# Multi-head latent attention gated by a routed LoRA branch, plus residual

A Trainium2 kernel in raw Bass, and a series of changes to it. Each change is traced through the code, then its result is given.

A prologue over eight 128-token tiles normalises `x`, projects it, and builds latents, rotary keys and query inputs; eight iterations of 32 steps then compute scores, softmax, products with the latents and the output. PE does all matmuls and transposes, ACT makes rounded high parts and exponentials, and DVE and Pool subtract to form the low parts, so that most products run on split operands. Weight absorption, query, merge and output work are fillers that alternate between two PSUM banks through `rBank`, in the order that `RING` counts. Each engine has its own queue, and every order between engines comes from a semaphore count such as `s_full`, `s_drained`, `s_qkl` or `s_ql`. Pool also waits on its own semaphores between instructions that cover different partition ranges.

## The inputs

The reference program's inputs, by name, type and shape:

~~~text
L0_attn_x: float32 [2, 512, 512]
L0_attn_wq_a: float32 [192, 512]
L0_attn_q_norm_w: float32 [192]
L0_attn_wq_b: float32 [6144, 192]
L0_attn_wkv_a: float32 [128, 512]
L0_attn_kv_norm_w: float32 [64]
L0_attn_wkv_b: float32 [8192, 64]
L0_attn_wo: float32 [512, 4096]
L0_ffn_W_base: float32 [512, 512]
L0_ffn_b_base: float32 [512]
L0_ffn_W_router: float32 [8, 512]
L0_ffn_lora_A: float32 [8, 16, 512]
L0_ffn_lora_B: float32 [8, 512, 16]
~~~

## The kernel

This version passes the check below. Parts that the changes do not touch are left out, as marked.

~~~python
import concourse.bass as bass
from concourse import mybir
from contextlib import ExitStack
f32 = mybir.dt.float32
f32r = mybir.dt.float32r
f16 = mybir.dt.float16
bf16 = mybir.dt.bfloat16
u32 = mybir.dt.uint32
ALU = mybir.AluOpType
ACT = mybir.ActivationFunctionType
AX = mybir.AxisListType
P = 128
B, S, D = 2, 512, 512
NT = B * S // P
KD = D // P
NH, NOPE, ROPE, VD = 32, 128, 64, 128
QL, KL = 192, 64
NE, R = 8, 16
EPS_LN, EPS_RMS = 1e-5, 1e-6
LORA_SCALE = 32.0 / 16.0
NQ = S // P
GT = 2
HP = 2
NP = NH // HP
GP = 2
NI = NP // GP
UPI = GP * B * HP
NU = NI * UPI
SPI = UPI * NQ
NN = NU * NQ
OPI = GP * B
NO = NI * OPI
C1 = QL + KL + ROPE + NE * R + NE
cQ, cC, cK, cH, cL = 0, QL, QL + KL, QL + KL + ROPE, QL + KL + ROPE + NE * R
PS = 1024.0
MASKED = -1e37
CONSTS = 9
# ... lines 38 to 40 left out
WAF = wK + HP * KL
wV = 0
wO = wV + HP * KL
WMF = wO + HP * D
def fillers(it, s):
    pair, uu, qt = it * GP + s // 16, (s % 16) // 4, s % 4
    out = []
    if qt == 2 and UPI * it + s // 4 + 3 < NU:
        out.append(("q", UPI * it + s // 4 + 3))
    if uu == 0 and qt == 3 and pair + 1 < NP:
        out.append(("A", pair + 1))
    if s % 8 == 5 and OPI * it + s // 8 >= 1:
        out.append(("OT", OPI * it + s // 8 - 1))
    if s in (4, 5) and it == 0:
        out.append(("HT", s - 4))
    if s in OUT_STEPS:
        out.append(("out", NT * (it - 1) + OUT_STEPS.index(s)) if it else ("ffn", OUT_STEPS.index(s)))
    if s in M_STEPS:
        out.append(("M", GP * it + M_STEPS.index(s)))
    return out
OUT_STEPS = [7, 8, 11, 12, 15, 16, 17, 20]
M_STEPS = [24, 28]
SWAP = [i ^ 1 for i in range(32)]
START = [("A", 0), ("q", 0), ("q", 1), ("q", 2)]
DRAIN = [("OT", NO - 1)] + [("out", NT * (NI - 1) + t) for t in range(NT)]
RING = {}
for _item in START + [i for it in range(NI) for s in range(SPI) for i in fillers(it, s)] + DRAIN:
    RING[_item] = len(RING)
ORDER = list(RING)
DR = {_item: _n + 1 for _n, _item in enumerate(i for i in ORDER if i[0] != "q")}
RPI = sum(len(fillers(1, s)) for s in range(SPI))
DPI = RPI - UPI
def W(it, value, rate):
    return value if isinstance(it, int) else it * rate + (value - rate)
def attention_kernel(nc, x, w1, wb, lbt, wp, qw, kvw, bb, cosq, sinq, cosk, sink, identd, maskd, identbd,
                     iotad, out):
    ctx = ExitStack()
    with ctx:
        def sb(name, shape, dt=f32):
            return ctx.enter_context(nc.sbuf_tensor(name, shape, dt))
        def sem(name):
            return ctx.enter_context(nc.semaphore(name))
        bank = [ctx.enter_context(nc.psum_tensor(f"bank{i}", [P, 512], f32)) for i in range(8)]
# ... lines 84 to 87 left out
        CQ = sb("CQ", [P, S])
        SQ = sb("SQ", [P, S])
        CK = sb("CK", [P, NQ, ROPE])
        SK = sb("SK", [P, NQ, ROPE])
# ... lines 92 to 103 left out
        WA = [Wbuf[:, i * WAF:(i + 1) * WAF] for i in range(2)]
        WM = [Wbuf[:, 2 * WAF + i * WMF:2 * WAF + (i + 1) * WMF] for i in range(2)]
        with ExitStack() as early:
            wbh, wbl = (early.enter_context(nc.sbuf_tensor(n, [P, KD, D], f32r)) for n in ("wbh", "wbl"))
# ... lines 108 to 118 left out
        nmax = sb("nmax", [P, 8])
        sums = sb("sums", [P, 4, NQ * HP])
        rinv = sb("rinv", [P, 2, NQ * HP])
        s_x = [sem(f"x{t}") for t in range(NT)]
        s_const, s_kconst, s_wbd = sem("constants_loaded"), sem("latent_constants_loaded"), sem("wb_loaded")
# ... lines 124 to 134 left out
        s_ms = sem("mean_squares_ready")
        s_qk, s_qkh, s_qkl = sem("kcqn_psum"), sem("kcqn_high"), sem("kcqn_low")
        s_pool = sem("gpsimd_chain")
        s_ed, s_ex = sem("router_gap_ready"), sem("router_exp")
# ... lines 139 to 143 left out
        s_sw = [sem(f"q_swapped{i}") for i in range(2)]
        s_qc, s_qv, s_qa, s_qh, s_ql = sem("q_copied"), sem("q_sin"), sem("q_roped"), sem("q_high"), sem("q_low")
        s_S, s_max, s_exp = sem("scores"), sem("row_max"), sem("row_exp")
        s_T, s_ph, s_pl = sem("probsT"), sem("probsT_high"), sem("probsT_low")
# ... lines 148 to 151 left out
        def unit_of(n):
            return n // NQ
        start_ctx = ExitStack()
        def st(name, shape, dt=f32):
            return start_ctx.enter_context(nc.sbuf_tensor(name, shape, dt))
# ... lines 157 to 181 left out
        Pr = [sb(f"probs{i}", [P, S]) for i in range(4)]
        osb = [sb(f"osb{i}", [P, NQ, P]) for i in range(2)]
        OTh, OTl = sb("OTh", [P, GP, B * S], f32r), sb("OTl", [P, GP, B * S], f32r)
        Mh, Ml = sb("Mh", [P, GP, D], f32r), sb("Ml", [P, GP, D], f32r)
# ... lines 186 to 191 left out
            def load_x(t):
                if t >= 4:
                    sp.wait_ge(s_xn, t - 3)
                sp.dma_start(xin[t % 4][:, :], x_t[:, t, :]).then_inc(s_x[t], 16)
# ... lines 196 to 204 left out
            def load(it, p, pair, which):
                if which == 0:
                    sp.dma_start(WA[p % 2], wp[pair, :, 0:WAF]).then_inc(s_wa[p % 2], 16)
                else:
                    sp.dma_start(WM[p % 2], wp[pair, :, WAF:WAF + WMF]).then_inc(s_wm[p % 2], 16)
# ... lines 210 to 223 left out
            def swap(it, u):
                i = u % 2
                sp.wait_ge(s_qc, W(it, u + 1, UPI))
                sp.dma_start(qs[i][KL:P:2, :], q32[i][KL + 1:P:2, :]).then_inc(s_sw[i], 16)
                sp.dma_start(qs[i][KL + 1:P:2, :], q32[i][KL:P:2, :]).then_inc(s_sw[i], 16)
            def step(it, k, s):
                for kind, p in fillers(k, s):
                    if kind == "q":
                        swap(it, p)
                for kind, p in fillers(k, s - 3) if s >= 3 else ():
                    if kind in ("A", "M") and p + 2 < NP:
                        sp.wait_ge(s_drained, W(it, DR[kind, p], DPI))
                        if kind == "A":
                            sp.wait_ge(s_wr, W(it, p + 1, GP))
                        nxt = p + 2 if isinstance(it, int) else sp.snap(it * GP + (p + 2 - GP * k))
                        load(it, p, nxt, 0 if kind == "A" else 1)
# ... lines 240 to 254 left out
        def _(pe):
            pe.wait_ge(s_id, 16)
            three = ((0, 0), (0, 1), (1, 0))
            def x_transposes(t):
                pe.wait_ge(s_xn, t + 1)
                if t >= 2:
                    pe.wait_ge(s_xl, t - 1)
                for k in range(KD):
                    mm = pe.transpose(bank[t % 2][:, k * P:(k + 1) * P], xn[t % 2][:, k * P:(k + 1) * P], ident[:, :])
                mm.then_inc(s_xt, 1)
# ... lines 265 to 277 left out
            def key_query_transposes(t):
                if t % GT == 0:
                    g = t // GT
                    pe.wait_ge(s_kc, g + 1)
                    pe.wait_ge(s_qn, g + 1)
                    pe.wait_ge(s_qd, g + 1)
                if t >= 2:
                    pe.wait_ge(s_qkl, t - 1)
                for j, src in enumerate((kc[:, t, :], qn[:, t, 0:P], qn[:, t, P:2 * P])):
                    mm = pe.transpose(bank[4 + t % 2][:, j * P:(j + 1) * P], src, ident[:, :])
                mm.then_inc(s_qk, 1)
            def ring_slot(it, item):
                r = RING[item]
                if r >= 2:
                    kind, i = ORDER[r - 2]
                    if kind == "q":
                        pe.wait_ge(s_qc, W(it, i + 1, UPI))
                    else:
                        pe.wait_ge(s_drained, W(it, DR[kind, i], DPI))
                return rBank[r % 2]
            def absorb(it, p):
                dst = ring_slot(it, ("A", p))
                pe.wait_ge(s_wa[p % 2], W(it, 16 * (p // 2 + 1), 16 * GP // 2))
                w = WA[p % 2]
                for c in range(2):
                    for h in range(HP):
                        o = (c * HP + h) * KL
                        mm = pe.matmul(dst[:, o:o + KL], w[:, wQ + h * 256 + c * P:wQ + h * 256 + (c + 1) * P],
                                       w[:, wK + h * KL:wK + (h + 1) * KL], start=True, stop=True)
                mm.then_inc(s_full, 1)
            def query(it, u):
                p, b, h = u // 4, (u // 2) % 2, u % 2
                dst = ring_slot(it, ("q", u))
                if u % 4 == 0:
                    pe.wait_ge(s_drained, W(it, DR["A", p], DPI))
                    pe.wait_ge(s_wr, W(it, p + 1, GP))
                h_, l_ = QWh[p % 2], QWl[p % 2]
                cols = slice(b * S, (b + 1) * S)
                work = ((h_, 0, R1), (h_, 0, R2), (l_, 0, R1), (h_, 1, R3), (l_, 1, R3))
                for n, (w, c, r) in enumerate(work):
                    mm = pe.matmul(dst[:, :], w[:, c, h, :], r[:, cols], start=(n == 0), stop=(n == 4))
                mm.then_inc(s_full, 1)
            def merge(it, p):
                dst = ring_slot(it, ("M", p))
                pe.wait_ge(s_wm[p % 2], W(it, 16 * (p // 2 + 1), 16 * GP // 2))
                w = WM[p % 2]
                for h in range(HP):
                    mm = pe.matmul(dst[h * KL:(h + 1) * KL, :], w[:, wV + h * KL:wV + (h + 1) * KL],
                                   w[:, wO + h * D:wO + (h + 1) * D], start=True, stop=True)
                mm.then_inc(s_full, 1)
            def out_transposes(it, ob):
                dst = ring_slot(it, ("OT", ob))
                pe.wait_ge(s_o, W(it, ob + 1, OPI))
                for q in range(NQ):
                    mm = pe.transpose(dst[:, q * P:(q + 1) * P], osb[ob % 2][:, q, :], ident[:, :])
                mm.then_inc(s_full, 1)
# ... lines 334 to 345 left out
            def lora_transposes(it, g):
                dst = ring_slot(it, ("HT", g))
                pe.wait_ge(s_hw, 1)
                for j in range(4):
                    mm = pe.transpose(dst[:, j * P:(j + 1) * P], hw[:, 4 * g + j, :], ident[:, :])
                mm.then_inc(s_full, 1)
            def linear(it, t):
                dst = ring_slot(it, ("ffn", t))
                if t == 0:
                    pe.wait_ge(s_wbl, KD)
                    pe.wait_ge(s_drained, DR["HT", 1])
                n, tok = 0, slice(t * P, (t + 1) * P)
                for k in range(KD):
                    for a, b in three:
                        pe.matmul(dst[:, :], (xTh, xTl)[a][:, k, tok], (wbh, wbl)[b][:, k, :],
                                  start=(n == 0), stop=False)
                        n += 1
                pe.matmul(dst[:, :], hwT[:, t, :], lbT[:, :], start=False, stop=True).then_inc(s_full, 1)
            fill = {"HT": lora_transposes, "ffn": linear, "A": absorb, "q": query, "M": merge, "OT": out_transposes, "out": out_project}
            def scores(it, n):
                u, qt = unit_of(n), n % NQ
                b = (u // 2) % 2
                if qt == 0:
                    pe.wait_ge(s_ql, W(it, u + 1, UPI))
                w = (qt + 1) * P
                dst = sBank[n % 2]
                for m, (a, k) in enumerate(((qh, kTh), (qh, kTl), (ql, kTh))):
                    pe.matmul(dst[:, 0:w], a[u % 4][:, qt * P:(qt + 1) * P], k[:, b * S:b * S + w],
                              start=(m == 0), stop=False)
                pe.matmul(dst[:, w - P:w], identb[:, :], mask[:, :], start=False, stop=True).then_inc(s_S, 1)
            def transposes(it, n):
                pe.wait_ge(s_exp, W(it, n + 1, SPI))
                if n >= 2:
                    pe.wait_ge(s_pl, W(it, n - 1, SPI))
                for k in range(n % NQ + 1):
                    mm = pe.transpose(tBank[n % 2][:, k * P:(k + 1) * P], Pr[n % 4][:, k * P:(k + 1) * P], ident[:, :])
                mm.then_inc(s_T, 1)
            def times_latents(it, n):
                u, qt = unit_of(n), n % NQ
                b, h, ob = (u // 2) % 2, u % 2, u // 2
                pe.wait_ge(s_pl, W(it, n + 1, SPI))
                if h == 0 and qt == 0 and ob >= 2:
                    pe.wait_ge(s_o, W(it, ob - 1, OPI))
                dst = oBank[ob % 2][:, (qt * HP + h) * KL:(qt * HP + h + 1) * KL]
                m, last = 0, 3 * (qt + 1) - 1
                for k in range(qt + 1):
                    for a, c in ((Ph, ch), (Ph, cl), (Pl, ch)):
                        mm = pe.matmul(dst, a[n % 4][:, k * P:(k + 1) * P], c[:, b * NQ + k, :],
                                       start=(m == 0), stop=(m == last))
                        m += 1
                mm.then_inc(s_PV, 1)
            x_transposes(0)
            for t in range(NT):
                if t + 1 < NT:
                    x_transposes(t + 1)
                project(t)
                if t == 3:
                    key_query_transposes(0)
                    key_query_transposes(1)
                if t == 5:
                    key_query_transposes(2)
                    key_query_transposes(3)
                    absorb(0, 0)
                if t == 6:
                    query(0, 0)
            query(0, 1)
            for t in range(NQ, NT):
                key_query_transposes(t)
            def step(it, k, s):
                n = SPI * k + s
                transposes(it, n)
                if n + 2 < NN:
                    scores(it, n + 2)
                for kind, i in fillers(k, s):
                    fill[kind](it, i)
                if n >= 2:
                    times_latents(it, n - 2)
            pe.wait_ge(s_xl, NT)
            pe.wait_ge(s_prc, NT)
            pe.wait_ge(s_const, 16 * CONSTS)
            pe.wait_ge(s_qkl, NT)
            scores(0, 0)
            scores(0, 1)
            query(0, 2)
            for s in range(SPI):
                step(0, 0, s)
            with pe.Fori(1, NI - 1) as i:
                for s in range(SPI):
                    step(i, 1, s)
            for s in range(SPI):
                step(NI - 1, NI - 1, s)
            times_latents(0, NN - 2)
            times_latents(0, NN - 1)
            for kind, i in DRAIN:
                fill[kind](0, i)
        @block.scalar
        def _(act):
            act.dma_start(ident[:, :], identd).then_inc(s_id, 16)
            for i in range(2):
                act.dma_start(w1raw[:, 2 * i:2 * i + 2, :], w1[:, 2 * i:2 * i + 2, :]).then_inc(s_w1d[i], 16)
            def high_x(t):
                act.wait_ge(s_xt, t + 1)
                act.activation(xTh[:, :, t * P:(t + 1) * P], bank[t % 2][:, :].rearrange("p (k t) -> p k t", k=KD),
                               ACT.Copy).then_inc(s_xh, 1)
            def copy_projection(t):
                act.wait_ge(s_pr, t + 1)
                act.activation(pr[:, t, :], bank[2 + t % 2][:, 0:C1], ACT.Copy).then_inc(s_prc, 1)
            def root(t):
                act.wait_ge(s_varq, t + 1)
                act.activation(rstd[:, t:t + 1], mv[:, t, 1:2], ACT.Sqrt, bias=eps[:, 0:1]).then_inc(s_sq, 1)
            def high_w1(i):
                act.wait_ge(s_w1d[i], 16)
                act.activation(w1h[:, 2 * i:2 * i + 2, :], w1raw[:, 2 * i:2 * i + 2, :], ACT.Copy).then_inc(s_w1h, 1)
            def rms_roots(g):
                act.wait_ge(s_ms, g + 1)
                act.activation(ms[:, g * GT:(g + 1) * GT, :], ms[:, g * GT:(g + 1) * GT, :], ACT.Sqrt).then_inc(s_rms, 1)
            def copies(g):
                ts = slice(g * GT, (g + 1) * GT)
                act.wait_ge(s_cf, g + 1)
                act.activation(ch[:, ts, :], cf[:, ts, :], ACT.Copy).then_inc(s_ch, 1)
                act.wait_ge(s_qn, g + 1)
                act.activation(qn[:, ts, QL:256], qn[:, ts, P:QL], ACT.Copy).then_inc(s_qd, 1)
            def high_kq(t):
                act.wait_ge(s_qk, t + 1)
                src = bank[4 + t % 2]
                for j, dst in enumerate((kTh, R1, R3)):
                    c = act.activation(dst[:, t * P:(t + 1) * P], src[:, j * P:(j + 1) * P], ACT.Copy)
                c.then_inc(s_qkh, 1)
            def high(it, item):
                kind, i = item
                r = RING[item]
                src = rBank[r % 2]
                if kind == "A":
                    act.wait_ge(s_full, W(it, r + 1, RPI))
                    act.activation(QWh[i % 2][:, :, :, 0:KL], src[:, 0:4 * KL].rearrange("p (c h k) -> p c h k", c=2, h=2),
                                   ACT.Copy).then_inc(s_hi, 1)
                if kind == "q":
                    act.wait_ge(s_full, W(it, r + 1, RPI))
                    if i >= 2:
                        act.wait_ge(s_ql, W(it, i - 1, UPI))
                    act.activation(q32[i % 2][:, :], src[:, :], ACT.Copy).then_inc(s_qc, 1)
                if kind == "M":
                    act.wait_ge(s_full, W(it, r + 1, RPI))
                    act.activation(Mh[:, i % GP, :], src[:, :], ACT.Identity, scale=kvs[:, 0:1]).then_inc(s_hi, 1)
                if kind == "OT":
                    act.wait_ge(s_full, W(it, r + 1, RPI))
                    act.activation(OTh[:, (i // B) % GP, (i % B) * S:(i % B + 1) * S], src[:, :], ACT.Copy).then_inc(s_hi, 1)
            def high_rope_weights(it, p):
                act.wait_ge(s_wa[p % 2], W(it, 16 * (p // 2 + 1), 16 * GP // 2))
                if p >= 2:
                    act.wait_ge(s_full, W(it, RING["q", 4 * p - 5] + 1, RPI))
                act.activation(QWh[p % 2][:, :, :, KL:P],
                               WA[p % 2][:, wR:wR + 4 * ROPE].rearrange("p (c h k) -> p c h k", c=2, h=2),
                               ACT.Copy).then_inc(s_wrh, 1)
            def high_query(it, u):
                act.wait_ge(s_qa, W(it, u + 1, UPI))
                if u >= 4:
                    act.wait_ge(s_S, W(it, NQ * (u - 3), SPI))
                act.activation(qh[u % 4][:, :], q32[u % 2][:, :], ACT.Copy).then_inc(s_qh, 1)
            def exps(it, n):
                u, qt = unit_of(n), n % NQ
                w = (qt + 1) * P
                act.wait_ge(s_max, W(it, n + 1, SPI))
                act.activation(Pr[n % 4][:, 0:w], sBank[n % 2][:, 0:w], ACT.Exp, bias=nmax[:, n % 8:n % 8 + 1],
                               scale=1.0, accum_out=sums[:, (u // 2) % 4, qt * HP + u % 2:qt * HP + u % 2 + 1])\
                   .then_inc(s_exp, 1)
            def high_probs(it, n):
                w = (n % NQ + 1) * P
                act.wait_ge(s_T, W(it, n + 1, SPI))
                if n >= 4:
                    act.wait_ge(s_PV, W(it, n - 3, SPI))
                act.activation(Ph[n % 4][:, 0:w], tBank[n % 2][:, 0:w], ACT.Copy, scale=PS).then_inc(s_ph, 1)
            def high_wb(i):
                act.activation(wbh[:, 2 * i:2 * i + 2, :], wbraw[:, 2 * i:2 * i + 2, :], ACT.Copy).then_inc(s_wbh, 1)
            act.wait_ge(s_eps, 1)
            root(0)
            root(1)
            high_w1(0)
            high_x(0)
            high_w1(1)
            for t in range(NT):
                if t + 2 < NT:
                    root(t + 2)
                if t + 1 < NT:
                    high_x(t + 1)
                copy_projection(t)
                if t in (0, 1):
                    act.wait_ge(s_wbd, 16)
                    high_wb(t)
                if t % 2 == 1:
                    rms_roots(t // 2)
                if t in (2, 4, 6):
                    copies(t // 2 - 1)
                if t in (3, 5):
                    high_kq(t - 3)
                    high_kq(t - 2)
                if t == 5:
                    high_rope_weights(0, 0)
                    high(0, ("A", 0))
            copies(3)
            high_query(0, 0)
            high_kq(4)
            high_kq(5)
            high_kq(6)
            high_kq(7)
            high_query(0, 1)
            act.wait_ge(s_ed, 1)
            act.activation(eg[:, :], gap[:, :], ACT.Exp).then_inc(s_ex, 1)
            def step(it, k, s):
                n = SPI * k + s
                high_probs(it, n)
                for kind, i in fillers(k, s):
                    if kind == "A":
                        high_rope_weights(it, i)
                for item in fillers(k, s - 1) if s else ():
                    if item[0] != "q":
                        high(it, item)
                if n + 2 < NN:
                    exps(it, n + 2)
                for item in fillers(k, s):
                    if item[0] == "q":
                        high(it, item)
                if s % 4 == 3 and UPI * k + s // 4 + 2 < NU:
                    high_query(it, UPI * k + s // 4 + 2)
            exps(0, 0)
            exps(0, 1)
            for s in range(SPI):
                step(0, 0, s)
            with act.Fori(1, NI - 1) as i:
                for s in range(SPI):
                    step(i, 1, s)
            for s in range(SPI):
                step(NI - 1, NI - 1, s)
            high(0, DRAIN[0])
            for t in range(NT):
                if t >= 4:
                    act.wait_ge(s_g, t - 3)
                act.activation(Pr[t % 4][:, :], gate[:, t, :], ACT.Sigmoid).then_inc(s_sig, 1)
        @block.gpsimd
        def _(pool):
            chain = [0]
            def link(ins):
                chain[0] += 1
                ins.then_inc(s_pool, 1)
                pool.wait_ge(s_pool, chain[0])
            def rope_weights(it, p):
                pool.wait_ge(s_wrh, W(it, p + 1, GP))
                raw = WA[p % 2][:, wR:wR + 4 * ROPE].rearrange("p (c h k) -> p c h k", c=2, h=2)
                hi, lo = QWh[p % 2][:, :, :, KL:P], QWl[p % 2][:, :, :, KL:P]
                pool.tensor_tensor(lo, raw, hi.bitcast(f32), ALU.subtract).then_inc(s_wr, 1)
            def rope(it, u):
                i = u % 2
                pool.wait_ge(s_ql, W(it, u, UPI))
                if u % 4 == 3 and u // 4 + 1 < NP:
                    pool.wait_ge(s_wr, W(it, (u + 1) // 4 + 1, GP))
                pool.wait_ge(s_sw[i], W(it, 32 * ((u - 3) // 2 + 1), 32 * UPI // 2))
                pool.tensor_tensor(q32[i][KL:P, :], q32[i][KL:P, :], CQ[KL:P, :], ALU.mult)
                pool.tensor_tensor(qs[i][KL:P, :], qs[i][KL:P, :], SQ[KL:P, :], ALU.mult).then_inc(s_qv, 1)
                pool.wait_ge(s_qv, W(it, u + 1, UPI))
                pool.tensor_tensor(q32[i][KL:P, :], q32[i][KL:P, :], qs[i][KL:P, :], ALU.add).then_inc(s_qa, 1)
                low_query(it, u)
            def keys(g):
                ts, qs_ = slice(g * GT, (g + 1) * GT), slice(g * GT % NQ, g * GT % NQ + GT)
                pool.wait_ge(s_prc, (g + 1) * GT)
                xk = pr[:, ts, cK:cK + ROPE]
                xe = xk.rearrange("p t (j a) -> p t j a", a=2)
                se = SK[:, qs_, :].rearrange("p t (j a) -> p t j a", a=2)
                te = t2[:, ts, :].rearrange("p t (j a) -> p t j a", a=2)
                pool.tensor_tensor(kc[:, ts, KL:], xk, CK[:, qs_, :], ALU.mult)
                pool.tensor_tensor(te[:, :, :, 0], xe[:, :, :, 1], se[:, :, :, 0], ALU.mult)
                link(pool.tensor_tensor(te[:, :, :, 1], xe[:, :, :, 0], se[:, :, :, 1], ALU.mult))
                pool.tensor_tensor(kc[:, ts, KL:], kc[:, ts, KL:], t2[:, ts, :], ALU.add)
                pool.wait_ge(s_cf, g + 1)
                pool.tensor_tensor(kc[:, ts, 0:KL], cf[:, ts, :], kvw_s[:, :].unsqueeze(1).to_broadcast([P, GT, KL]),
                                   ALU.mult).then_inc(s_kc, 1)
                pool.wait_ge(s_ch, g + 1)
                link(pool.tensor_tensor(cl[:, ts, :], cf[:, ts, :], ch[:, ts, :], ALU.subtract))
            def low_query(it, u):
                pool.wait_ge(s_qh, W(it, u + 1, UPI))
                pool.tensor_tensor(ql[u % 4][:, :], q32[u % 2][:, :], qh[u % 4][:, :].bitcast(f32), ALU.subtract)\
                    .then_inc(s_ql, 1)
            def finish_rope(u):
                i = u % 2
                if u == 2:
                    pool.wait_ge(s_hw, 1)
                pool.wait_ge(s_qc, u + 1)
                pool.tensor_tensor(qs[i][KL:P, :], qs[i][KL:P, :], SQ[KL:P, :], ALU.mult).then_inc(s_qv, 1)
                pool.wait_ge(s_qv, u + 1)
                pool.tensor_tensor(q32[i][KL:P, :], q32[i][KL:P, :], qs[i][KL:P, :], ALU.add).then_inc(s_qa, 1)
                low_query(0, u)
            pool.memset(eps[:, :], EPS_LN).then_inc(s_eps, 1)
            pool.wait_ge(s_kconst, 16 * 4)
            link(pool.tensor_scalar(kvw_s[:, :], kvwb[:, :], float(NOPE + ROPE) ** -0.5, 1.0, ALU.mult, ALU.mult))
            for t in range(NT - 1):
                if t in (0, 1, 3, 5):
                    k = (0, 1, 3, 5).index(t)
                    pool.wait_ge(s_wbh, k // 2 + 1)
                    pool.tensor_tensor(wbl[:, k, :], wbraw[:, k, :], wbh[:, k, :].bitcast(f32), ALU.subtract)\
                        .then_inc(s_wbl, 1)
                if t in (2, 4, 6):
                    keys(t // 2 - 1)
            rope_weights(0, 0)
            finish_rope(0)
            keys(3)
            finish_rope(1)
            pool.wait_ge(s_wt, 1)
            pool.tensor_tensor(hw[:, :, :].rearrange("p t (e r) -> p (t e) r", e=NE),
                               pr[:, :, cH:cH + NE * R].rearrange("p t (e r) -> p t e r", e=NE),
                               oh[:, 0, :, :].unsqueeze(3).to_broadcast([P, NT, NE, R]), ALU.mult).then_inc(s_hw, 1)
            finish_rope(2)
            def step(it, k, s):
                for kind, i in fillers(k, s):
                    if kind == "A":
                        rope_weights(it, i)
                for kind, i in fillers(k, s - 1) if s else ():
                    if kind == "q":
                        rope(it, i)
            for s in range(SPI):
                step(0, 0, s)
            pool.wait_ge(s_full, RING["ffn", NT - 1] + 1)
            pool.memset(acc[:, :, :], 0.0).then_inc(s_acc0, 1)
            with pool.Fori(1, NI - 1) as i:
                for s in range(SPI):
                    step(i, 1, s)
            for s in range(SPI):
                step(NI - 1, NI - 1, s)
            for t in range(NT):
                pool.wait_ge(s_sig, t + 1)
                pool.tensor_tensor(gate[:, t, :], gate[:, t, :], Pr[t % 4][:, :], ALU.mult).then_inc(s_g, 1)
            for t in range(NT):
                if t == 0:
                    pool.wait_ge(s_xr, 16)
                pool.wait_ge(s_fm, t + 1)
                pool.tensor_tensor(acc[:, t, :], acc[:, t, :], xres[t], ALU.add).then_inc(s_fx, 1)
        @block.vector
        def _(dve):
            chain = [0]
            def link(ins):
                chain[0] += 1
                ins.then_inc(s_dv, 1)
                dve.wait_ge(s_dv, chain[0])
            def variance(t):
                dve.wait_ge(s_x[t], 16)
                link(dve.bn_stats(stats[:, t, :], xin[t % 4][:, :]))
                dve.bn_aggr(mv[:, t, :], stats[:, t, :]).then_inc(s_varq, 1)
            def normalise(t):
                dve.wait_ge(s_sq, t + 1)
                link(dve.reciprocal(rstd[:, t:t + 1], rstd[:, t:t + 1]))
                if t >= 2:
                    dve.wait_ge(s_xt, t - 1)
                dve.tensor_scalar(xn[t % 2][:, :], xin[t % 4][:, :], mv[:, t, 0:1], rstd[:, t:t + 1],
                                  ALU.subtract, ALU.mult).then_inc(s_xn, 1)
            def low_x(t):
                dve.wait_ge(s_xh, t + 1)
                tok = slice(t * P, (t + 1) * P)
                dve.tensor_tensor(xTl[:, :, tok], bank[t % 2][:, :].rearrange("p (k t) -> p k t", k=KD),
                                  xTh[:, :, tok].bitcast(f32), ALU.subtract).then_inc(s_xl, 1)
            def squares(t):
                dve.wait_ge(s_prc, t + 1)
                dve.tensor_tensor_reduce(qn[:, t, 0:QL], pr[:, t, cQ:cQ + QL], pr[:, t, cQ:cQ + QL], 1.0 / QL, EPS_RMS,
                                         ALU.mult, ALU.add, ms[:, t, 0:1])
                ins = dve.tensor_tensor_reduce(cf[:, t, :], pr[:, t, cC:cC + KL], pr[:, t, cC:cC + KL], 1.0 / KL, EPS_RMS,
                                               ALU.mult, ALU.add, ms[:, t, 1:2])
                if t % GT == GT - 1:
                    ins.then_inc(s_ms, 1)
            def latents(g):
                ts = slice(g * GT, (g + 1) * GT)
                dve.wait_ge(s_rms, g + 1)
                link(dve.reciprocal(ms[:, ts, :], ms[:, ts, :]))
                for t in range(g * GT, (g + 1) * GT):
                    ins = dve.tensor_scalar(cf[:, t, :], pr[:, t, cC:cC + KL], ms[:, t, 1:2], None, ALU.mult)
                ins.then_inc(s_cf, 1)
                for t in range(g * GT, (g + 1) * GT):
                    ins = dve.scalar_tensor_tensor(out=qn[:, t, 0:QL], in0=pr[:, t, cQ:cQ + QL], scalar=ms[:, t, 0:1],
                                                   in1=qwb[:, :], op0=ALU.mult, op1=ALU.mult)
                ins.then_inc(s_qn, 1)
            def low_w1(i):
                dve.wait_ge(s_w1h, i + 1)
                dve.tensor_tensor(w1l[:, 2 * i:2 * i + 2, :], w1raw[:, 2 * i:2 * i + 2, :],
                                  w1h[:, 2 * i:2 * i + 2, :].bitcast(f32), ALU.subtract).then_inc(s_w1l, 1)
            def low_kq(t):
                dve.wait_ge(s_qkh, t + 1)
                src = bank[4 + t % 2]
                c = slice(t * P, (t + 1) * P)
                dve.tensor_tensor(kTl[:, c], src[:, 0:P], kTh[:, c].bitcast(f32), ALU.subtract)
                dve.tensor_tensor(R2[:, c], src[:, P:2 * P], R1[:, c].bitcast(f32), ALU.subtract)
                dve.tensor_tensor(R3[KL:P, c], src[KL:P, 2 * P:3 * P], R3[KL:P, c].bitcast(f32), ALU.subtract)\
                   .then_inc(s_qkl, 1)
            def drain(it, item):
                kind, i = item
                r = RING[item]
                src = rBank[r % 2]
                if kind == "A":
                    dve.wait_ge(s_hi, W(it, HI[item] + 1, HPI))
                    dst = QWh[i % 2][:, :, :, 0:KL]
                    dve.tensor_tensor(QWl[i % 2][:, :, :, 0:KL], src[:, 0:4 * KL].rearrange("p (c h k) -> p c h k", c=2, h=2),
                                      dst.bitcast(f32), ALU.subtract).then_inc(s_drained, 1)
                if kind == "M":
                    dve.wait_ge(s_hi, W(it, HI[item] + 1, HPI))
                    dve.scalar_tensor_tensor(out=Ml[:, i % GP, :], in0=src[:, :], scalar=kvs[:, 0:1],
                                             in1=Mh[:, i % GP, :].bitcast(f32), op0=ALU.mult, op1=ALU.subtract)\
                       .then_inc(s_drained, 1)
                if kind == "OT":
                    dve.wait_ge(s_hi, W(it, HI[item] + 1, HPI))
                    j, c = (i // B) % GP, slice((i % B) * S, (i % B + 1) * S)
                    dve.tensor_tensor(OTl[:, j, c], src[:, :], OTh[:, j, c].bitcast(f32), ALU.subtract)\
                       .then_inc(s_drained, 1)
                if kind == "HT":
                    dve.wait_ge(s_full, r + 1)
                    dve.tensor_copy(hwT[:, 4 * i:4 * i + 4, :], src[:, :].rearrange("p (t c) -> p t c", t=4))\
                       .then_inc(s_drained, 1)
                if kind == "ffn":
                    dve.wait_ge(s_full, r + 1)
                    dve.tensor_tensor(gate[:, i, :], src[:, :], bbb[:, :], ALU.add).then_inc(s_drained, 1)
                if kind == "out":
                    t = i % NT
                    dve.wait_ge(s_full, W(it, r + 1, RPI))
                    if i == 0 or not isinstance(it, int):
                        dve.wait_ge(s_acc0, 1)
                    ins = dve.tensor_tensor(acc[:, t, :], acc[:, t, :], src[:, :], ALU.add)
                    ins.then_inc(s_drained, 1)
                    if i >= NT * (NI - 1):
                        dve.wait_ge(s_drained, DR[item])
                        dve.wait_ge(s_g, t + 1)
                        dve.tensor_tensor(acc[:, t, :], acc[:, t, :], gate[:, t, :], ALU.mult).then_inc(s_fm, 1)
            def first_rope(u):
                i, src = u % 2, rBank[RING["q", u] % 2]
                dve.wait_ge(s_full, RING["q", u] + 1)
                if u >= 2:
                    dve.wait_ge(s_ql, u - 1)
                dve.stream_shuffle(qs[i][KL:P, :], src[KL:P, :], SWAP)
                dve.tensor_tensor(q32[i][:, :], src[:, :], CQ[:, :], ALU.mult).then_inc(s_qc, 1)
            variance(0)
            variance(1)
            normalise(0)
            normalise(1)
            low_w1(0)
            low_x(0)
            low_w1(1)
            variance(2)
            for t in range(NT):
                if t + 2 < NT:
                    normalise(t + 2)
                if t + 3 < NT:
                    variance(t + 3)
                if t + 1 < NT:
                    low_x(t + 1)
                if t == 0:
                    dve.wait_ge(s_kconst, 16 * 4)
                if t in (2, 4, 6):
                    latents(t // 2 - 1)
                squares(t)
                dve.max(top[:, t, :], pr[:, t, cL:cL + NE])
                if t in (3, 5):
                    low_kq(t - 3)
                    low_kq(t - 2)
                if t == 5:
                    drain(0, START[0])
                if t == 6:
                    dve.wait_ge(s_const, 16 * CONSTS)
                    first_rope(0)
            latents(3)
            low_kq(4)
            low_kq(5)
            dve.tensor_tensor(gap[:, :], top[:, :, 1], top[:, :, 0], ALU.subtract).then_inc(s_ed, 1)
            for t in range(NT):
                ins = dve.max_index(topi[:, t, :], top[:, t, :], pr[:, t, cL:cL + NE])
            link(ins)
            first_rope(1)
            low_kq(6)
            low_kq(7)
            dve.tensor_scalar(kvs[:, :], kvcol[:, :], 1.0 / PS, None, ALU.mult)
            link(dve.tensor_copy(idx[:, :, :], topi[:, :, 0:2]))
            row = iota[:, :].unsqueeze(1).to_broadcast([P, NT, NE])
            for j in range(2):
                dve.tensor_tensor(oh[:, j, :, :], row, idx[:, :, j:j + 1].to_broadcast([P, NT, NE]), ALU.is_equal)
            dve.wait_ge(s_ex, 1)
            link(dve.tensor_scalar(p12[:, 1, :], eg[:, :], 1.0, 1.0 / LORA_SCALE, ALU.add, ALU.mult))
            link(dve.reciprocal(p12[:, 0, :], p12[:, 1, :]))
            link(dve.tensor_tensor(p12[:, 1, :], eg[:, :], p12[:, 0, :], ALU.mult))
            for j in range(2):
                ins = dve.tensor_tensor(oh[:, j, :, :], oh[:, j, :, :],
                                        p12[:, j, :].unsqueeze(2).to_broadcast([P, NT, NE]), ALU.mult)
            link(ins)
            dve.tensor_tensor(oh[:, 0, :, :], oh[:, 0, :, :], oh[:, 1, :, :], ALU.add).then_inc(s_wt, 1)
            def row_max(it, n):
                w = (n % NQ + 1) * P
                dve.wait_ge(s_S, W(it, n + 1, SPI))
                dve.tensor_reduce(nmax[:, n % 8:n % 8 + 1], sBank[n % 2][:, 0:w], AX.X, ALU.max, negate=True)\
                   .then_inc(s_max, 1)
            def low_probs(it, n):
                w = (n % NQ + 1) * P
                dve.wait_ge(s_ph, W(it, n + 1, SPI))
                dve.scalar_tensor_tensor(out=Pl[n % 4][:, 0:w], in0=tBank[n % 2][:, 0:w], scalar=PS,
                                         in1=Ph[n % 4][:, 0:w], op0=ALU.mult, op1=ALU.subtract).then_inc(s_pl, 1)
            def normalise_block(it, ob):
                dve.wait_ge(s_PV, W(it, NQ * HP * (ob + 1), SPI))
                dve.reciprocal(rinv[:, ob % 2, :], sums[:, ob % 4, :]).then_inc(s_ri, 1)
                dve.wait_ge(s_ri, W(it, ob + 1, OPI))
                dve.tensor_tensor(osb[ob % 2][:, :, :].rearrange("p q (h c) -> p (q h) c", h=HP),
                                  oBank[ob % 2][:, :].rearrange("p (m c) -> p m c", c=KL),
                                  rinv[:, ob % 2, :].unsqueeze(2).to_broadcast([P, NQ * HP, KL]), ALU.mult)\
                   .then_inc(s_o, 1)
            def step(it, k, s):
                n = SPI * k + s
                if n + 2 < NN:
                    row_max(it, n + 2)
                for item in fillers(k, s - 1) if s else ():
                    drain(it, item)
                low_probs(it, n)
                if s % 8 == 3 and n > 8:
                    normalise_block(it, OPI * k + s // 8 - 1)
# ... lines 858 to 870 left out
HI = {}
# ... lines 872 to 874 left out
HPI = 2 * GP + OPI
_OUTS = [((B, S, D), "float32")]
def _tables():
# ... lines 878 to 885 left out
    sinq = np.concatenate([np.zeros((KL, S), np.float32), s2.T], axis=0)
    cosk = (c2 * scale).reshape(NQ, P, ROPE).transpose(1, 0, 2)
    sink = (s2 * scale).reshape(NQ, P, ROPE).transpose(1, 0, 2)
    mask = np.triu(np.full((P, P), MASKED, np.float32), 1)
    return cosq, sinq, cosk, sink, np.eye(P, dtype=np.float32), mask, np.tile(np.arange(NE, dtype=np.float32), (P, 1))
def kernel(**inputs):
# ... lines 892 to 896 left out
    def by_rows(w):
        return w.reshape(KD, P, -1).transpose(1, 0, 2)
# ... lines 899 to 917 left out
    for name, v in zip(names, arrays_in):
        v = np.ascontiguousarray(v)
        arrays[f"in_{name}"] = v
        args.append(nc.dram_tensor(f"in_{name}", v.shape, mybir.dt.from_np(v.dtype), kind="ExternalInput").ap())
    args.append(nc.dram_tensor("out_0", _OUTS[0][0], f32, kind="ExternalOutput").ap())
# ... lines 923 to 926 left out
~~~

## The check

Each version is built for the chip and then run in the instruction-level simulator with its race detector on. The run must end, and the outputs must be finite and agree with the reference within bounds. A version can fail by a data race (a PSUM bank conflict among them), a semaphore race, a deadlock, NaN or inf, wrong values, a read of memory that it has not written, or a refusal by the build. The simulator fills memory that was never written with NaN and refuses most reads of bytes that still belong to an earlier tile.

## Change 1, to the kernel above

~~~diff
--- before.py
+++ after.py
@@ -402,11 +402,13 @@
                 if t == 3:
                     key_query_transposes(0)
                     key_query_transposes(1)
+                if t == 4:
+                    absorb(0, 0)
                 if t == 5:
                     key_query_transposes(2)
                     key_query_transposes(3)
-                    absorb(0, 0)
                 if t == 6:
+                    pe.wait_ge(s_qkl, NQ)
                     query(0, 0)
             query(0, 1)
             for t in range(NQ, NT):
@@ -528,22 +530,23 @@
                     root(t + 2)
                 if t + 1 < NT:
                     high_x(t + 1)
+                if t in (2, 4, 6):
+                    rms_roots(t // 2 - 1)
+                if t in (4, 6):
+                    high_kq(t - 4)
+                    high_kq(t - 3)
                 copy_projection(t)
                 if t in (0, 1):
                     act.wait_ge(s_wbd, 16)
                     high_wb(t)
-                if t % 2 == 1:
-                    rms_roots(t // 2)
                 if t in (2, 4, 6):
                     copies(t // 2 - 1)
-                if t in (3, 5):
-                    high_kq(t - 3)
-                    high_kq(t - 2)
-                if t == 5:
+                if t == 4:
                     high_rope_weights(0, 0)
                     high(0, ("A", 0))
+            rms_roots(3)
+            high_query(0, 0)
             copies(3)
-            high_query(0, 0)
             high_kq(4)
             high_kq(5)
             high_kq(6)
@@ -632,7 +635,6 @@
                 pool.tensor_tensor(qs[i][KL:P, :], qs[i][KL:P, :], SQ[KL:P, :], ALU.mult).then_inc(s_qv, 1)
                 pool.wait_ge(s_qv, u + 1)
                 pool.tensor_tensor(q32[i][KL:P, :], q32[i][KL:P, :], qs[i][KL:P, :], ALU.add).then_inc(s_qa, 1)
-                low_query(0, u)
             pool.memset(eps[:, :], EPS_LN).then_inc(s_eps, 1)
             pool.wait_ge(s_kconst, 16 * 4)
             link(pool.tensor_scalar(kvw_s[:, :], kvwb[:, :], float(NOPE + ROPE) ** -0.5, 1.0, ALU.mult, ALU.mult))
@@ -644,15 +646,19 @@
                         .then_inc(s_wbl, 1)
                 if t in (2, 4, 6):
                     keys(t // 2 - 1)
-            rope_weights(0, 0)
+                if t == 4:
+                    rope_weights(0, 0)
             finish_rope(0)
             keys(3)
+            low_query(0, 0)
             finish_rope(1)
+            low_query(0, 1)
             pool.wait_ge(s_wt, 1)
             pool.tensor_tensor(hw[:, :, :].rearrange("p t (e r) -> p (t e) r", e=NE),
                                pr[:, :, cH:cH + NE * R].rearrange("p t (e r) -> p t e r", e=NE),
                                oh[:, 0, :, :].unsqueeze(3).to_broadcast([P, NT, NE, R]), ALU.mult).then_inc(s_hw, 1)
             finish_rope(2)
+            low_query(0, 2)
             def step(it, k, s):
                 for kind, i in fillers(k, s):
                     if kind == "A":
@@ -794,12 +800,12 @@
                     dve.wait_ge(s_kconst, 16 * 4)
                 if t in (2, 4, 6):
                     latents(t // 2 - 1)
+                if t in (4, 6):
+                    low_kq(t - 4)
+                    low_kq(t - 3)
                 squares(t)
                 dve.max(top[:, t, :], pr[:, t, cL:cL + NE])
-                if t in (3, 5):
-                    low_kq(t - 3)
-                    low_kq(t - 2)
-                if t == 5:
+                if t == 4:
                     drain(0, START[0])
                 if t == 6:
                     dve.wait_ge(s_const, 16 * CONSTS)
~~~

The change moves `absorb(0, 0)` and its copies and drain to `t == 4`, shifts `rms_roots`, `high_kq` and `low_kq`, separates `low_query` from `finish_rope`, and adds a `s_qkl` wait before `query(0, 0)`. Two things are to be checked: whether `query(0, 0)` reads `R2` and `R3` only after `low_kq(3)`, and whether `keys(3)`, `high_query(0, 0)` and `low_query(0, 0)` wait without a cycle.

`query(0, 0)` reads columns 0 to 511 of `R2` and `R3`, four tiles. `low_kq(t)` raises `s_qkl` once per tile, and `pe.wait_ge(s_qkl, NQ)` asks for 4, so `low_kq(3)` is complete first.

Pool issues `finish_rope(0)`, `keys(3)`, `low_query(0, 0)`; ACT issues `rms_roots(3)`, `high_query(0, 0)`, `copies(3)`. `high_query(0, 0)` needs only `s_qa` from `finish_rope(0)`, and `keys(3)` needs `s_ch` from `copies(3)`, so there is no cycle.

The diff removes `low_query(0, u)`, with its wait on `s_qh`, from behind the add on `q32[i][KL:P, :]`. That add's 64 partitions are dealt to the Q7 cores from partition 64, so its first core reads 64 to 79; `keys(3)` opens on all 128, where the fifth core reads them. Its wait for `s_prc` at 8 is met by `copy_projection(7)`, ahead of `high_query(0, 0)` on ACT. The Trainium skill's "GPSIMD Engine Reference" says consecutive Pool instructions are no barrier between cores, so the two cores race. `finish_rope(1)` behind `low_query(0, 0)` has the same fault, later in the queue.

Verdict: it fails with a data race.

Result: the version failed with a data race.

~~~text
RaceCondition: Serialization hazard (Pool instruction with Q7 core 0 reading SBUF partitions 64-79 then Pool instruction with Q7 core 4 reading SBUF partitions 64-79): the earlier instruction is Pool instruction #32 and engine Pool is only synchronized with Pool instructions through #31 when the current instruction issues; two Q7 cores both reading, or both writing, the same 16 SBUF partitions at the same time can corrupt data and hang the Pool engine (seen on trn2 hardware). Make the Pool engine wait for the earlier instruction's completion before it issues the current one.
Earlier instruction:
I-3885 :  PL TensorTensor wait:S[q_sin]>=1 out=[dt.float32@q32_0_set+32768:[[512, 64], [1, 512]]] in=[dt.float32@q32_0_set+32768:[[512, 64], [1, 512]], dt.float32@qs0_set+32768:[[512, 64], [1, 512]]] op=AluOpType.add  update:S[q_roped]++1
[cut]
~~~

## Change 2, to the kernel above

~~~diff
--- before.py
+++ after.py
@@ -402,6 +402,8 @@
                 if t == 3:
                     key_query_transposes(0)
                     key_query_transposes(1)
+                if t == 4:
+                    absorb(0, 0)
                 if t == 5:
                     key_query_transposes(2)
                     key_query_transposes(3)
@@ -528,22 +530,23 @@
                     root(t + 2)
                 if t + 1 < NT:
                     high_x(t + 1)
+                if t in (2, 4, 6):
+                    rms_roots(t // 2 - 1)
+                if t in (4, 6):
+                    high_kq(t - 4)
+                    high_kq(t - 3)
                 copy_projection(t)
                 if t in (0, 1):
                     act.wait_ge(s_wbd, 16)
                     high_wb(t)
-                if t % 2 == 1:
-                    rms_roots(t // 2)
                 if t in (2, 4, 6):
                     copies(t // 2 - 1)
-                if t in (3, 5):
-                    high_kq(t - 3)
-                    high_kq(t - 2)
-                if t == 5:
+                if t == 4:
                     high_rope_weights(0, 0)
                     high(0, ("A", 0))
+            rms_roots(3)
+            high_query(0, 0)
             copies(3)
-            high_query(0, 0)
             high_kq(4)
             high_kq(5)
             high_kq(6)
@@ -626,6 +629,8 @@
                     .then_inc(s_ql, 1)
             def finish_rope(u):
                 i = u % 2
+                if u == 1:
+                    pool.wait_ge(s_ql, 1)
                 if u == 2:
                     pool.wait_ge(s_hw, 1)
                 pool.wait_ge(s_qc, u + 1)
@@ -644,10 +649,13 @@
                         .then_inc(s_wbl, 1)
                 if t in (2, 4, 6):
                     keys(t // 2 - 1)
-            rope_weights(0, 0)
+                if t == 4:
+                    rope_weights(0, 0)
             finish_rope(0)
             keys(3)
+            low_query(0, 0)
             finish_rope(1)
+            low_query(0, 1)
             pool.wait_ge(s_wt, 1)
             pool.tensor_tensor(hw[:, :, :].rearrange("p t (e r) -> p (t e) r", e=NE),
                                pr[:, :, cH:cH + NE * R].rearrange("p t (e r) -> p t e r", e=NE),
~~~

The change adds `absorb(0, 0)` at `t == 4`, moves `rms_roots`, `high_kq` and `rope_weights`, adds a `s_ql` wait to `finish_rope`, and adds two `low_query` calls after it. Two things are to be checked: whether `s_ql` rises exactly once per query unit, and whether `s_full` reaches `RING["q", 0] + 1` only after `query(0, 0)` has written its `rBank`.

`finish_rope` still ends with `low_query(0, u)`, and Pool now also calls `low_query(0, 0)` and `low_query(0, 1)`. Each call raises `s_ql`, so three units give five increments, and `s_ql` reaches 3 while unit 2 has no `ql`. The wait in `scores` is no longer sound.

PE calls `absorb(0, 0)` at `t == 4` and again at `t == 5`, so `s_full` is 2 before `query(0, 0)` at `t == 6`. `RING["q", 0] + 1` is 2, so `first_rope(0)` may read `rBank[1]` early.

The second `absorb` breaks sooner than both. `RING["A", 0]` is 0, so `ring_slot` skips `if r >= 2:` and returns `rBank[0]` again; `s_wa[0]` at 16 is already met. ACT reads that bank in `high(0, ("A", 0))`. The transposes just ahead on PE wait for `s_qd` at 2, from `copies(1)`, which ACT issues before that read. Write and read of one bank are unordered, and the Trainium skill's "PSUM — Partial Sum Buffer" says the hardware does not arbitrate. PE issues this write before the query and before any `low_query`.

Verdict: it fails with a data race.

Result: the version failed with a data race.

~~~text
PsumBankConflict: PSUM bank conflict (core 0): PE WRITE(bank6) and the earlier Activation READ(bank6) both use PSUM bank 6, partitions 0-31, and nothing orders them: the earlier instruction is Activation instruction #39 and engine PE is only synchronized with Activation instructions through #37. Two engines may not access one 2048-byte PSUM bank within the same 32-partition quadrant at the same time, reads included and whether or not their bytes overlap (here partitions 0-127 on Activation and 0-127 on PE): the bank is one single-ported RAM per partition and the hardware does not arbitrate. On trn2 the NEFF runs to completion and NRT reports TRAINIUM_NC_ERROR_TYPE_PSUM_COLLISION (NRT_EXEC_COMPLETED_WITH_ERR, code 1004), a colliding read can return corrupted data and a colliding Activation or DVE write is mostly dropped; measured for every pairing of a PE write, an Activation read or write and a DVE read or write in one block, clean across quadrants and across banks. Order the two with a semaphore wait, or put them on different banks. (neuron-cc's scheduler fences such pairs, in a pass concourse does not run; Tile serializes the accesses to each PSUM bank.)
[cut]
~~~

## Change 3, to the kernel above

~~~diff
--- before.py
+++ after.py
@@ -402,11 +402,13 @@
                 if t == 3:
                     key_query_transposes(0)
                     key_query_transposes(1)
+                if t == 4:
+                    absorb(0, 0)
                 if t == 5:
                     key_query_transposes(2)
                     key_query_transposes(3)
-                    absorb(0, 0)
                 if t == 6:
+                    pe.wait_ge(s_qkl, NQ)
                     query(0, 0)
             query(0, 1)
             for t in range(NQ, NT):
@@ -528,22 +530,23 @@
                     root(t + 2)
                 if t + 1 < NT:
                     high_x(t + 1)
+                if t in (2, 4, 6):
+                    rms_roots(t // 2 - 1)
+                if t in (4, 6):
+                    high_kq(t - 4)
+                    high_kq(t - 3)
                 copy_projection(t)
                 if t in (0, 1):
                     act.wait_ge(s_wbd, 16)
                     high_wb(t)
-                if t % 2 == 1:
-                    rms_roots(t // 2)
                 if t in (2, 4, 6):
                     copies(t // 2 - 1)
-                if t in (3, 5):
-                    high_kq(t - 3)
-                    high_kq(t - 2)
-                if t == 5:
+                if t == 4:
                     high_rope_weights(0, 0)
                     high(0, ("A", 0))
+            rms_roots(3)
+            high_query(0, 0)
             copies(3)
-            high_query(0, 0)
             high_kq(4)
             high_kq(5)
             high_kq(6)
@@ -626,13 +629,15 @@
                     .then_inc(s_ql, 1)
             def finish_rope(u):
                 i = u % 2
+                if u == 1:
+                    pool.wait_ge(s_ql, 1)
                 if u == 2:
                     pool.wait_ge(s_hw, 1)
                 pool.wait_ge(s_qc, u + 1)
                 pool.tensor_tensor(qs[i][KL:P, :], qs[i][KL:P, :], SQ[KL:P, :], ALU.mult).then_inc(s_qv, 1)
                 pool.wait_ge(s_qv, u + 1)
                 pool.tensor_tensor(q32[i][KL:P, :], q32[i][KL:P, :], qs[i][KL:P, :], ALU.add).then_inc(s_qa, 1)
-                low_query(0, u)
+                pool.wait_ge(s_qa, u + 1)
             pool.memset(eps[:, :], EPS_LN).then_inc(s_eps, 1)
             pool.wait_ge(s_kconst, 16 * 4)
             link(pool.tensor_scalar(kvw_s[:, :], kvwb[:, :], float(NOPE + ROPE) ** -0.5, 1.0, ALU.mult, ALU.mult))
@@ -644,15 +649,19 @@
                         .then_inc(s_wbl, 1)
                 if t in (2, 4, 6):
                     keys(t // 2 - 1)
-            rope_weights(0, 0)
+                if t == 4:
+                    rope_weights(0, 0)
             finish_rope(0)
             keys(3)
+            low_query(0, 0)
             finish_rope(1)
+            low_query(0, 1)
             pool.wait_ge(s_wt, 1)
             pool.tensor_tensor(hw[:, :, :].rearrange("p t (e r) -> p (t e) r", e=NE),
                                pr[:, :, cH:cH + NE * R].rearrange("p t (e r) -> p t e r", e=NE),
                                oh[:, 0, :, :].unsqueeze(3).to_broadcast([P, NT, NE, R]), ALU.mult).then_inc(s_hw, 1)
             finish_rope(2)
+            low_query(0, 2)
             def step(it, k, s):
                 for kind, i in fillers(k, s):
                     if kind == "A":
~~~

The change moves `absorb(0, 0)` earlier, shifts ACT's `rms_roots` and `high_kq`, separates `low_query` from `finish_rope`, and adds waits on `s_qkl`, `s_ql` and `s_qa`. Two things are to be checked: whether `low_kq` at `t` 3 and 5 receives `s_qkh` from ACT's later `high_kq` without a cycle, and whether each `low_query` reads `q32` and `qh` only after both are complete.

DVE calls `low_kq(0)` and `low_kq(1)` at `t == 3`, `low_kq(2)` and `low_kq(3)` at `t == 5`; ACT's `high_kq` runs at `t` 4 and 6. Ahead of `high_kq(0)`, ACT needs `variance(6)`, `normalise(5)` and `squares(3)`, all issued by DVE before `low_kq(0)`, and transposes from PE's `t == 3`. Ahead of `high_kq(2)` it needs `normalise(7)` and `squares(5)`, both before `low_kq(2)`. PE's wait for `s_qkl` at 4 stands behind `x_transposes(7)`, so `high_x(7)` is not held. No cycle forms.

The add in `finish_rope(u)` completes `q32` and raises `s_qa`; `high_query(0, u)` waits for `u + 1` there, writes `qh` and raises `s_qh`; `low_query(0, u)` waits for `u + 1` of that. Both inputs are complete, and `s_ql` gets three increments for three units.

`pool.wait_ge(s_qa, u + 1)` finishes the add on partitions 64 to 127 before `keys(3)` uses all 128. `pool.wait_ge(s_ql, 1)` finishes `low_query(0, 0)` before `finish_rope(1)`, and `s_hw` guards `finish_rope(2)`.

Verdict: it passes the check.

Result: the version passed the check.

## Change 4, on top of change 3

~~~diff
--- before.py
+++ after.py
@@ -539,14 +539,18 @@
                 if t in (0, 1):
                     act.wait_ge(s_wbd, 16)
                     high_wb(t)
+                if t % 2 == 1:
+                    rms_roots(t // 2)
                 if t in (2, 4, 6):
                     copies(t // 2 - 1)
-                if t == 4:
+                if t in (3, 5):
+                    high_kq(t - 3)
+                    high_kq(t - 2)
+                if t == 5:
                     high_rope_weights(0, 0)
                     high(0, ("A", 0))
-            rms_roots(3)
+            copies(3)
             high_query(0, 0)
-            copies(3)
             high_kq(4)
             high_kq(5)
             high_kq(6)
@@ -803,12 +807,12 @@
                     dve.wait_ge(s_kconst, 16 * 4)
                 if t in (2, 4, 6):
                     latents(t // 2 - 1)
+                if t in (4, 6):
+                    low_kq(t - 4)
+                    low_kq(t - 3)
                 squares(t)
                 dve.max(top[:, t, :], pr[:, t, cL:cL + NE])
-                if t in (3, 5):
-                    low_kq(t - 3)
-                    low_kq(t - 2)
-                if t == 5:
+                if t == 4:
                     drain(0, START[0])
                 if t == 6:
                     dve.wait_ge(s_const, 16 * CONSTS)
~~~

The change adds `rms_roots` and `high_kq` calls at odd `t` on ACT, moves the `("A", 0)` copies to `t == 5`, and moves `low_kq` and the `("A", 0)` drain to even `t` on DVE. Two things are to be checked: whether each group of `ms` is rooted exactly once, and whether `drain` can receive `s_hi` without ACT first needing a later `squares`.

ACT keeps `rms_roots(t // 2 - 1)` at `t` 2, 4 and 6 and gains `rms_roots(t // 2)` at `t` 1, 3, 5 and 7. Group 0 is rooted at `t == 1` and `t == 2`, groups 1 and 2 also twice, group 3 once. The function reads and writes `ms[:, g * GT:(g + 1) * GT, :]` in place. The second `rms_roots(0)` waits for `s_ms` at 1, which `squares(1)` raised before the first; between the two, ACT waits for nothing that follows the first one's `s_rms`. The Trainium skill's "VectorE: DVE Perf Modes" says AWS's compiler treats a same-engine read after write as needing a semaphore, and gives a ScalarE case. The read of `ms` races with the earlier write, and it would also take a root of a root.

DVE's drain at `t == 4` waits for `s_hi` from `high(0, ("A", 0))`, now at ACT's `t == 5` behind `rms_roots(2)`. That waits for `s_ms` at 3, from `squares(5)`, which DVE issues behind the drain. This circle is a second fault, a deadlock, but ACT issues the double root at `t == 2`, before either engine gets there.

Verdict: it fails with a data race.

Result: the version failed with a data race.

~~~text
RaceCondition: Single-core race (core 0)
READ(ms) without proper synchronization with prior op WRITE(ms) which is Activation instruction #17, but this READ is only synchronized with Activation instructions through #15.
Prior Instruction I-2916 : ACT Activation wait:S[mean_squares_ready]>=1 out=[dt.float32@ms_set:[[16, 128], [1, 4]]] in=[dt.float32@ms_set:[[16, 128], [1, 4]], 0, 1, 0] func=ActivationFunctionType.Sqrt  update:S[rms_done]++1
Current Instruction I-2922 : ACT Activation wait:S[mean_squares_ready]>=1 out=[dt.float32@ms_set:[[16, 128], [1, 4]]] in=[dt.float32@ms_set:[[16, 128], [1, 4]], 0, 1, 0] func=ActivationFunctionType.Sqrt  update:S[rms_done]++1
~~~
